# A change to a kernel

A Trainium2 kernel in raw Bass. Each change is traced through the code before it is run; then its result is given, and at the end why.

## The inputs

From the reference program:

~~~python
kernel_name = 'mk_adaln_ffn_d1_seqx_r4_7113fd'
_drawn_inputs = setup_inputs
def setup_inputs(seed: int=0):
    np.random.seed(seed)
    _w = jnp.asarray
    def _rec_inputs():
        import jax
        import jax.numpy as jnp
        _rk = jax.random.key(seed)
        x = -0.000125 + 0.9999 * jax.random.normal(jax.random.fold_in(_rk, 1), (128, 64, 256), jnp.float32)
        _lenS = 64 - jax.random.randint(jax.random.fold_in(_rk, 7), (128,), 0, max(1, 64 // 4) + 1, jnp.int32)
        _lenS2 = 64 - jax.random.randint(jax.random.fold_in(_rk, 8), (128,), 0, max(1, 64 // 4) + 1, jnp.int32)
        cond_1024 = -0.00493535 + 1.00056 * jax.random.normal(jax.random.fold_in(_rk, 11), (128, 256), jnp.float32)
        return (x, cond_1024)
    x, cond_1024 = _rec_inputs()
    def _L0_cond_setup():
        import jax, jax.numpy as jnp
        import numpy as np
        import math
        N, T, D, H = (64, 128, 256, 256)
        key = jax.random.key(seed)
        k1, k2, k3, k4 = jax.random.split(key, 4)
        x = jax.random.normal(k1, (N, T, D), dtype=jnp.float32)
        h0 = jax.random.normal(k2, (N, H), dtype=jnp.float32)
        Wx = jax.random.normal(k3, (D, H), dtype=jnp.float32) / math.sqrt(D)
        Wh = jax.random.normal(k4, (H, H), dtype=jnp.float32) / math.sqrt(H)
        b = jnp.zeros((H,), dtype=jnp.float32)
        return {'x': x, 'h0': h0, 'Wx': Wx, 'Wh': Wh, 'b': b}
    _L0_cond_all = _L0_cond_setup()
    _L0_cond_in = {k: v for k, v in _L0_cond_all.items() if k in ('Wx', 'Wh', 'b')}
    del _L0_cond_all
    def _L0_ffn_setup():
        import jax, jax.numpy as jnp
        import numpy as np
        B, S, D, E = (2, 512, 256, 8)
        key = jax.random.key(seed)
        ks = jax.random.split(key, 5)
        x = jax.random.normal(ks[0], (B, S, D), dtype=jnp.float32)
        router_w = jax.random.normal(ks[1], (E, D), dtype=jnp.float32) * 0.02
        router_b = jnp.zeros((E,), dtype=jnp.float32)
        expert_w = jax.random.normal(ks[2], (E, D, D), dtype=jnp.float32) * 0.02
        expert_b = jnp.zeros((E, D), dtype=jnp.float32)
        return {'x': x, 'router_w': router_w, 'router_b': router_b, 'expert_w': expert_w, 'expert_b': expert_b}
    _L0_ffn_all = _L0_ffn_setup()
    _L0_ffn_in = {k: v for k, v in _L0_ffn_all.items() if k in ('router_w', 'router_b', 'expert_w', 'expert_b')}
    del _L0_ffn_all
    return {'x': x, 'cond_1024': cond_1024, 'L0_cond_Wx': _L0_cond_in['Wx'], 'L0_cond_Wh': _L0_cond_in['Wh'], 'L0_cond_b': _L0_cond_in['b'], 'L0_ffn_router_w': _L0_ffn_in['router_w'], 'L0_ffn_router_b': _L0_ffn_in['router_b'], 'L0_ffn_expert_w': _L0_ffn_in['expert_w'], 'L0_ffn_expert_b': _L0_ffn_in['expert_b']}
def setup_inputs(seed=0):
    import zlib
    import numpy as np
    out = dict(_drawn_inputs(seed))
    spreads = {'L0_cond_b': (0.0, 0.426),
     'L0_ffn_router_b': (0.0, 0.286),
     'L0_ffn_expert_b': (0.0, 0.457)}
    factors = {'cond_1024': 7.126}
    for name, (base, spread) in spreads.items():
        noise = np.random.default_rng([zlib.crc32(name.encode()), seed]).standard_normal(out[name].shape)
        drawn = base * np.exp(spread * noise) if base else spread * noise
        out[name] = jnp.asarray(drawn.astype(out[name].dtype))
    for name, factor in factors.items():
        out[name] = (out[name] * factor).astype(out[name].dtype)
    return out
~~~

## The kernel

This version passes the check below. Lines that stand in the diff are not repeated here, as marked.

~~~python
from contextlib import ExitStack
import concourse.bass as bass
from concourse import mybir
F32 = mybir.dt.float32
F32R = mybir.dt.float32r
BF16 = mybir.dt.bfloat16
U32 = mybir.dt.uint32
ALU = mybir.AluOpType
ACT = mybir.ActivationFunctionType
AX = mybir.AxisListType
P = 128
T = 64
D = 256
KC = D // P
E = 8
NTOK = P * T
GS = 4
NG = T // GS
GW = GS * P
# ... lines 20 to 27 stand in the diff
RW = 2 * D + 16
NT = NTOK // P + E
ROUND = 8388608.0
RB = 8
RP = 4
def later(i):
    return not (isinstance(i, int) and i == 0)
def adaln_moe_kernel(nc, xT, x, cT, Wx, Wh, b, rwT, rb, weT, be, out):
    ctx = ExitStack()
    with ctx:
        def sb(name, shape, dt=F32):
            return ctx.enter_context(nc.sbuf_tensor(name, shape, dt))
        def ps(name, shape, dt=F32):
            return ctx.enter_context(nc.psum_tensor(name, shape, dt))
        def sem(name):
            return ctx.enter_context(nc.semaphore(name))
        srt = nc.dram_tensor("sorted_rows", [ROWS, RW], F32).ap()
        out_rows = out.rearrange("n t d -> (n t) d")
        wx = sb("wx", [P, KC, D])
        wx_hi = sb("wx_hi", [P, KC, D], F32R)
        wx_lo = sb("wx_lo", [P, KC, D], F32R)
        wh = sb("wh", [P, KC, D])
        bias = sb("bias", [P, KC])
        idr = sb("idr", [P, 2 * LW])
        rb_bc = sb("rb_bc", [P, GS, E])
        we = sb("we", [P, KC, E * D])
        we_hi = [sb(f"we_hi{k}", [P, E * D], F32R) for k in range(KC)]
        we_lo = [sb(f"we_lo{k}", [P, E * D], F32R) for k in range(KC)]
        be2 = sb("be2", [2, E * D])
        be_hi = sb("be_hi", [2, E * D], F32R)
        be_t = sb("be_t", [2, E * D])
        be_parts = sb("be_parts", [2, E * D], F32R)
        ones2 = sb("ones2", [2, P], F32R)
# ... lines 61 to 71 stand in the diff
        h0 = sb("h0", [P, KC, P])
        hT = [sb(f"hT{i}", [P, KC, P]) for i in range(GS)]
        rows = [sb(f"rows{i}", [P, GS, RW]) for i in range(NB)]
        lg = sb("lg", [P, GS, E])
        mx = sb("mx", [P, GS])
        dl = sb("dl", [P, GS, E])
        ex = sb("ex", [P, GS, E])
        sm = sb("sm", [P, GS])
        sf = sb("sf", [P, GS])
# ... lines 81 to 101 stand in the diff
        hs_hi = [sb(f"hs_hi{i}", [P, KC, P], F32R) for i in range(RP)]
        hs_lo = [sb(f"hs_lo{i}", [P, KC, P], F32R) for i in range(RP)]
        pre = [[ps(f"pre{i}{j}", [P, GW]) for j in range(KC)] for i in range(2)]
        ptr = [ps(f"ptr{i}", [P, 512]) for i in range(2)]
        pcn = ps("pcn", [P, 512])
# ... lines 107 to 120 stand in the diff
        consts = sem("consts")
        g_chain = sem("g_chain")
        pool_go = sem("pool_go")
        v_chain = sem("v_chain")
        w_ready = sem("w_ready")
        split_ready = sem("split_ready")
        wx_done = sem("wx_done")
        pre_ready = sem("pre_ready")
        h_ready = sem("h_ready")
        tr_ready = sem("tr_ready")
        hn_ready = sem("hn_ready")
        d_ready = sem("d_ready")
        e_ready = sem("e_ready")
        oh_ready = sem("oh_ready")
# ... lines 135 to 144 stand in the diff
        tabp_ready = sem("tabp_ready")
        tab_ready = sem("tab_ready")
        t_in = [sem(f"t_in{i}") for i in range(RB)]
        t_tr = [sem(f"t_tr{i}") for i in range(RP)]
        t_hi = [sem(f"t_hi{i}") for i in range(RP)]
        t_lo = [sem(f"t_lo{i}") for i in range(RP)]
        t_y = [sem(f"t_y{i}") for i in range(RP)]
        t_o = [sem(f"t_o{i}") for i in range(RB)]
        t_out = [sem(f"t_out{i}") for i in range(RB)]
# ... lines 154 to 171 stand in the diff
                if later(i):
# ... lines 173 to 199 stand in the diff
                    if later(i):
                        sp.wait_ge(t_o[q], i)
                    sp.dma_start(tile_in[q][:, :], srt[bass.ds(starts[q], P), :]).then_inc(t_in[q], 16)
# ... lines 203 to 208 stand in the diff
            pool.memset(idr[:, 2 * LW - P:2 * LW], 0.0).then_inc(g_chain, 1)
            pool.memset(tri[:, :], 1.0).then_inc(g_chain, 1)
# ... lines 211 to 239 stand in the diff
                    pool.wait_ge(hn_ready, (NB * i + bs + 1) * GS)
                    pool.wait_ge(xn_in[bs], i * 16 + 16)
                    pool.sem_inc(pool_go, 1)
                    for s in range(GS):
                        pool.indirect_dma_start(
                            out=srt[:, :], out_offset=bass.IndirectOffsetOnAxis(ap=slot[bs][:, s:s + 1], axis=0),
                            in_=rows[bs][:, s, :], in_offset=None).then_inc(scat[bs], 16)
            last_token = pool.to_reg(NTOK - 1)
            with pool.Fori(0, NT // RB) as i:
                for q in range(RB):
                    pool.wait_ge(t_o[q], i + 1)
                    pool.sem_inc(pool_go, 1)
                    pool.indirect_dma_start(
                        out=out_rows, out_offset=bass.IndirectOffsetOnAxis(ap=tile_id[q][:, 0:1], axis=0),
                        in_=tile_out[q][:, :], in_offset=None,
                        bounds_check=last_token, oob_is_err=False).then_inc(t_out[q], 16)
            for q in range(RB):
# ... lines 257 to 262 stand in the diff
            act.dma_start(rb_bc[:, :, :], bass.AP(tensor=rb.tensor, offset=rb.offset,
                                                  ap=[[0, P], [0, GS], [1, E]])).then_inc(r_in, 16)
            act.dma_start(be2[:, :], bass.AP(tensor=be.tensor, offset=be.offset,
# ... lines 266 to 276 stand in the diff
                if s == 0 and later(i):
                    act.wait_ge(scat[bs], i * (16 * GS))
                act.wait_ge(tr_ready, t + 1)
                nc.scalar.copy(rows[bs][:, s, 0:COL_X], ptr[s % 2][:, 0:COL_X]).then_inc(hn_ready, 1)
            def exps(i, bs):
                act.wait_ge(d_ready, NB * i + bs + 1)
                nc.scalar.activation(ex[:, :, :], dl[:, :, :], ACT.Exp).then_inc(e_ready, 1)
            def body(i):
                for bs in range(NB):
                    last = (i, bs - 1) if bs else (i - 1, NB - 1)
                    for s in range(GS):
                        tanh(i, bs, s)
                        if s:
                            store_h(i, bs, s - 1)
                        elif bs or later(i):
                            store_h(*last, GS - 1)
                        if s == 1 and (bs or later(i)):
                            exps(*last)
            body(0)
            with act.Fori(1, NI) as i:
# ... lines 297 to 303 stand in the diff
                    act.wait_ge(t_tr[qp], n + 1)
                    if q >= RP or later(i):
                        act.wait_ge(t_y[qp], n)
                    nc.scalar.copy(hs_hi[qp][:, :, :].rearrange("p k n -> p (k n)"), pt2[qp][:, 0:D]).then_inc(t_hi[qp], 1)
# ... lines 308 to 316 stand in the diff
            dve.wait_ge(wx_in, 16)
            V.tensor_copy(wx_hi[:, :, :], wx[:, :, :]).then_inc(w_ready, 1)
            dve.wait_ge(w_ready, 1)
            V.tensor_tensor(wx_lo[:, :, :], wx[:, :, :], wx_hi[:, :, :].bitcast(F32), ALU.subtract).then_inc(w_ready, 1)
# ... lines 321 to 334 stand in the diff
                    return a[:, :].rearrange("p (s o) -> p s o", o=1).to_broadcast([P, GS, E])
                dve.wait_ge(hn_ready, (g + 1) * GS)
                V.tensor_tensor(lg[:, :, :], rows[bs][:, :, COL_L:COL_L + E], rb_bc[:, :, :], ALU.add).then_inc(v_chain, 1)
                dve.wait_ge(v_chain, c + 1)
                V.reduce_max(mx[:, :], lg[:, :, :], AX.X).then_inc(v_chain, 1)
                dve.wait_ge(v_chain, c + 2)
                V.tensor_tensor(dl[:, :, :], lg[:, :, :], over_e(mx), ALU.subtract).then_inc(d_ready, 1)
                dve.wait_ge(d_ready, g + 1)
                V.scalar_tensor_tensor(out=ea[:, :, :], in0=dl[:, :, :], scalar=0.0, in1=e_m8[:, :, :],
                                       op0=ALU.is_ge, op1=ALU.mult).then_inc(v_chain, 1)
# ... lines 345 to 374 stand in the diff
                V.reciprocal(rows[bs][:, :, COL_W], sm[:, :])
                V.tensor_copy(rows[bs][:, :, COL_ID].bitcast(U32), ids[:, bass.ds(g * GS, GS)]).then_inc(slots_ready, 1)
            def body(i, last=False):
                for bs in range(NB):
                    if bs or later(i):
# ... lines 380 to 419 stand in the diff
                ins.then_inc(h_chain, 1)
# ... lines 421 to 444 stand in the diff
                    dve.wait_ge(t_y[qp], n)
                dve.wait_ge(t_hi[qp], n + 1)
                V.tensor_tensor(hs_lo[qp][:, :, :].rearrange("p k n -> p (k n)"), pt2[qp][:, 0:D],
                                hs_hi[qp][:, :, :].rearrange("p k n -> p (k n)").bitcast(F32),
                                ALU.subtract).then_inc(t_lo[qp], 1)
            def tiles(i):
                low_parts(i, 0)
                for q in range(RB):
                    if q + 1 < RB:
                        low_parts(i, q + 1)
                    qp, n = q % RP, RB // RP * i + q // RP
                    if later(i):
                        dve.wait_ge(t_out[q], i * 16)
                    dve.wait_ge(t_y[qp], n + 1)
                    V.tensor_copy(tile_id[q][:, :], tile_in[q][:, COL_ID:COL_ID + 1].bitcast(U32))
                    V.scalar_tensor_tensor(out=tile_out[q][:, :], in0=py[qp][:, 0:D],
                                           scalar=tile_in[q][:, COL_W:COL_W + 1],
                                           in1=tile_in[q][:, COL_X:COL_X + D],
                                           op0=ALU.mult, op1=ALU.add).then_inc(t_o[q], 1)
            tiles(0)
            with dve.Fori(1, NT // RB) as i:
                tiles(i)
# ... lines 467 to 472 stand in the diff
                mm(pre[ring][j][:, :], wx_hi[:, k, cols], x_hi[ring][:, k, :], start=(k == 0), stop=False, skip_group_check=True)
                mm(pre[ring][j][:, :], wx_lo[:, k, cols], x_hi[ring][:, k, :], start=False, stop=False, skip_group_check=True)
                last = mm(pre[ring][j][:, :], wx_hi[:, k, cols], x_lo[ring][:, k, :], start=False, stop=False, skip_group_check=True)
                if s == GS - 1:
                    last.then_inc(wx_done, 1)
            def recur(i, bs, s, first=False):
                t = NB * GS * i + GS * bs + s
                old = h0 if first else hT[(s - 1) % GS]
                for j in range(KC):
# ... lines 482 to 488 stand in the diff
                t = NB * GS * i + GS * bs + s
                if later(i) or bs or s > 1:
                    pe.wait_ge(hn_ready, t - 1)
                for k in range(KC):
                    last = mm(ptr[s % 2][:, k * P:k * P + LW], hT[s][:, k, :], idr[:, k * LW:(k + 1) * LW],
# ... lines 494 to 522 stand in the diff
            body(0)
            with pe.Fori(1, NI - 1) as i:
                body(i)
            body(NI - 1, last=True)
# ... lines 527 to 538 stand in the diff
                qp, n = q % RP, RB // RP * i + q // RP
                pe.wait_ge(t_in[q], i * 16 + 16)
                if q >= RP or later(i):
                    pe.wait_ge(t_lo[qp], n)
                for k in range(KC):
                    last = nc.tensor.transpose(pt2[qp][:, k * P:(k + 1) * P], tile_in[q][:, k * LW:k * LW + P], idr[:, 0:P])
                last.then_inc(t_tr[qp], 1)
            def product(i, q, at):
                qp, n = q % RP, RB // RP * i + q // RP
                cols = bass.ds(at, D)
                if q >= RP:
                    pe.wait_ge(t_o[q - RP], i + 1)
                elif later(i):
                    pe.wait_ge(t_o[q + RP], i)
                mm(py[qp][:, 0:D], ones2[:, :], be_parts[:, cols], start=True, stop=False, skip_group_check=True)
                pe.wait_ge(t_hi[qp], n + 1)
                for k in range(KC):
                    mm(py[qp][:, 0:D], hs_hi[qp][:, k, :], we_hi[k][:, cols], start=False, stop=False, skip_group_check=True)
                    mm(py[qp][:, 0:D], hs_hi[qp][:, k, :], we_lo[k][:, cols], start=False, stop=False, skip_group_check=True)
                pe.wait_ge(t_lo[qp], n + 1)
                for k in range(KC):
                    last = mm(py[qp][:, 0:D], hs_lo[qp][:, k, :], we_hi[k][:, cols], start=False, stop=(k == KC - 1),
                              skip_group_check=True)
                last.then_inc(t_y[qp], 1)
            def tiles(i):
                matrix_at = column(pe, 1, i, (E - 1) * D)
                turn(i, 0)
                for q in range(RB):
                    if q + 1 < RB:
                        turn(i, q + 1)
                    product(i, q, matrix_at[q])
            tiles(0)
            with pe.Fori(1, NT // RB) as i:
                tiles(i)
def kernel(x, cond_1024, L0_cond_Wx, L0_cond_Wh, L0_cond_b, L0_ffn_router_w, L0_ffn_router_b, L0_ffn_expert_w,
           L0_ffn_expert_b):
    import numpy as np
    import concourse.bacc as bacc
    from concourse.bass_utils import run_bass_kernel_spmd
    def chunks(a):
        a = np.asarray(a)
        return np.ascontiguousarray(a.reshape(KC, P, -1).transpose(1, 0, 2).reshape(P, -1))
    x = np.ascontiguousarray(x)
    xT = np.ascontiguousarray(x.reshape(P, NG, GS, KC, P).transpose(1, 4, 3, 2, 0).reshape(NG, P, KC * GW))
    arrays = {
        "xT": xT,
        "x": x,
        "cT": chunks(np.asarray(cond_1024).T),
        "Wx": chunks(L0_cond_Wx),
        "Wh": chunks(L0_cond_Wh),
        "b": chunks(np.asarray(L0_cond_b).reshape(D, 1)),
        "rwT": chunks(np.asarray(L0_ffn_router_w).T),
        "rb": np.ascontiguousarray(L0_ffn_router_b).reshape(1, E),
        "weT": chunks(np.asarray(L0_ffn_expert_w).transpose(2, 0, 1).reshape(D, E * D)),
        "be": np.ascontiguousarray(L0_ffn_expert_b).reshape(1, E * D),
    }
    nc = bacc.Bacc("TRN2", target_bir_lowering=False, num_devices=1)
    args = [nc.dram_tensor(n, a.shape, mybir.dt.from_np(a.dtype), kind="ExternalInput").ap() for n, a in arrays.items()]
    out = nc.dram_tensor("out", (P, T, D), F32, kind="ExternalOutput").ap()
    adaln_moe_kernel(nc, *args, out)
    r = run_bass_kernel_spmd(nc, [arrays], core_ids=[0])
    return r.results[0]["out"]
~~~

## The check

Each version is built for the chip and then run in the instruction-level simulator with its race detector on. The run must end, and the outputs must be finite and agree with the reference within bounds. A version can fail by a data race, a semaphore race, a deadlock, NaN or inf, wrong values, a read of memory that it has not written, or a refusal by the build. The simulator fills memory that was never written with NaN and refuses most reads of bytes that still belong to an earlier tile.

## Change 1, to the kernel above

~~~diff
--- before.py
+++ after.py
@@ -20,8 +20,7 @@
 NB = 4
 NI = NG // NB
 CAP = NTOK + P
-FILL0 = E * CAP
-ROWS = FILL0 + P
+ROWS = E * CAP
 LW = P + E
 COL_L, COL_H1, COL_X = P, LW, LW + P
 COL_W, COL_ID = COL_X + D, COL_X + D + 1
@@ -61,11 +60,14 @@
         tri = sb("tri", [P, P], BF16)
         ones = sb("ones", [P, P], BF16)
         e_m8 = sb("e_m8", [P, GS, E])
-        e_cap = sb("e_cap", [P, GS, E])
         pid = sb("pid", [P, 1])
-        tile_row = sb("tile_row", [P, E])
+        tile_back = sb("tile_back", [P, 1])
+        e_tiles = sb("e_tiles", [P, E])
+        ones_f = sb("ones_f", [P, P])
+        warm = sb("warm", [P, KC])
         sgn = sb("sgn", [2, 1])
         ids = sb("ids", [P, T], U32)
+        x_first = sb("x_first", [P, KC, GW])
         xg = [sb(f"xg{i}", [P, KC, GW]) for i in range(2)]
         x_hi = [sb(f"x_hi{i}", [P, KC, GW], F32R) for i in range(2)]
         x_lo = [sb(f"x_lo{i}", [P, KC, GW], F32R) for i in range(2)]
@@ -81,21 +83,22 @@
         ea = sb("ea", [P, GS, E])
         ei = sb("ei", [P, GS])
         oh = sb("oh", [P, GS, E], BF16)
-        cum = [sb(f"cum{i}", [P, GS, E], BF16) for i in range(2)]
-        rk = sb("rk", [P, GS, E])
+        oh_sum = sb("oh_sum", [P, E])
+        cum = sb("cum", [P, E])
         rs = sb("rs", [P, GS, E])
         slot = [sb(f"slot{i}", [P, GS], U32) for i in range(NB)]
         filler = sb("filler", [P, RW])
-        fill_at = sb("fill_at", [1, E], U32)
         frac = sb("frac", [P, E])
         scan = [sb(f"scan{i}", [P, E // 2 + E]) for i in range(4)]
         cex = sb("cex", [P, E])
         inl = sb("inl", [P, E])
         inr = sb("inr", [P, E])
+        back = sb("back", [P, E])
         at_row = sb("at_row", [P, E])
         prod = sb("prod", [P, E])
-        tc = [sb(f"tc{i}", [P, 1]) for i in range(4)]
-        tab = sb("tab", [1, 2, P], U32)
+        inl_sum = sb("inl_sum", [P, 1])
+        tile_cols = sb("tile_cols", [P, 2])
+        tab = sb("tab", [2, NT], U32)
         tile_in = [sb(f"tile_in{i}", [P, RW]) for i in range(RB)]
         tile_id = [sb(f"tile_id{i}", [P, 1], U32) for i in range(RB)]
         tile_out = [sb(f"tile_out{i}", [P, D]) for i in range(RB)]
@@ -107,14 +110,19 @@
         prk = ps("prk", [P, 512])
         p_rank = prk[:, 0:GS * E].rearrange("p (s e) -> p s e", s=GS)
         p_cnt = pcn[:, 64:64 + E]
-        p_tab = pcn[0:1, 128:128 + 2 * P].rearrange("p (a n) -> p a n", a=2)
+        p_tab = pcn[0:2, 128:128 + NT]
         py = [pre[0][0], pre[0][1], pre[1][0], pre[1][1]]
         pt2 = [ptr[0], ptr[1], pcn, prk]
+        def acc(i, bs, s, j):
+            bank = (pcn, prk)[j] if bs == 0 and s % 2 and not later(i) else pre[bs % 2][j]
+            return bank[:, s * P:(s + 1) * P]
         wx_in = sem("wx_in")
         wh_in = sem("wh_in")
         b_in = sem("b_in")
         r_in = sem("r_in")
         be_in = sem("be_in")
+        x_first_in = sem("x_first_in")
+        x_rest_in = sem("x_rest_in")
         we_in = sem("we_in")
         xg_in = [sem(f"xg_in{i}") for i in range(2)]
         xn_in = [sem(f"xn_in{i}") for i in range(NB)]
@@ -135,10 +143,11 @@
         rank_ready = sem("rank_ready")
         slots_ready = sem("slots_ready")
         scat = [sem(f"scat{i}") for i in range(NB)]
-        cum_last = sem("cum_last")
+        sum_ready = sem("sum_ready")
+        cum_ready = sem("cum_ready")
         cnt_ready = sem("cnt_ready")
-        fill_ready = sem("fill_ready")
-        filled = [sem(f"filled{i}") for i in range(E + 1)]
+        filled = sem("filled")
+        we_ready = sem("we_ready")
         hi_ready = sem("hi_ready")
         h_chain = sem("h_chain")
         tabc_ready = sem("tabc_ready")
@@ -154,18 +163,13 @@
         block = ctx.enter_context(nc.Block())
         def column(eng, n, i, most):
             return nc.values_load_multi_w_load_instructions(
-                tab[0:1, n, bass.ds(i * RB, RB)], engines=[eng.engine], min_val=0, max_val=most,
+                tab[n:n + 1, bass.ds(i * RB, RB)], engines=[eng.engine], min_val=0, max_val=most,
                 skip_runtime_bounds_check_because="the table holds nothing else")[1]
-        def fill_behind(eng, first):
-            eng.wait_ge(fill_ready, 1)
-            for e in range(first, E, 2):
-                start = eng.value_load(fill_at[0:1, e:e + 1], min_val=0, max_val=FILL0 - P)
-                eng.dma_start(srt[bass.ds(start, P), :], filler[:, :]).then_inc(filled[e], 16)
         @block.sync
         def _(sp):
             def load_group(i, bs):
-                if later(i) or bs > 1:
-                    sp.wait_ge(split_ready, NB * i + bs - 1)
+                if later(i) or bs > 2:
+                    sp.wait_ge(split_ready, NB * i + bs - 2)
                 sp.dma_start(xg[bs % 2][:, :, :].rearrange("p k n -> p (k n)"),
                              xT[NB * i + bs, :, :]).then_inc(xg_in[bs % 2], 16)
             def load_rows(i, bs):
@@ -173,27 +177,28 @@
                     sp.wait_ge(scat[bs], i * (16 * GS))
                 sp.dma_start(rows[bs][:, :, COL_X:COL_X + D],
                              x[:, bass.ds((NB * i + bs) * GS, GS), :]).then_inc(xn_in[bs], 16)
-            sp.dma_start(wx[:, :, :].rearrange("p k n -> p (k n)"), Wx).then_inc(wx_in, 16)
-            load_group(0, 0)
+            first = xT[0, :, :].rearrange("p (k n) -> p k n", k=KC)
+            sp.dma_start(x_first[:, :, 0:P], first[:, :, 0:P]).then_inc(x_first_in, 16)
             sp.dma_start(h0[:, :, :].rearrange("p k n -> p (k n)"), cT).then_inc(wh_in, 16)
+            sp.dma_start(x_first[:, :, P:GW], first[:, :, P:GW]).then_inc(x_rest_in, 16)
             load_group(0, 1)
             load_rows(0, 0)
             def body(i):
                 for bs in range(0 if later(i) else 2, NB):
                     load_group(i, bs)
                     load_rows(*((i, bs - 1) if bs else (i - 1, NB - 1)))
+                    if not later(i):
+                        sp.wait_ge(consts, 1)
+                        for e in range((bs - 2) * E // 2, (bs - 1) * E // 2):
+                            sp.dma_start(srt[e * CAP:e * CAP + P, :], filler[:, :]).then_inc(filled, 16)
             body(0)
-            sp.wait_ge(consts, 1)
-            sp.dma_start(srt[FILL0:ROWS, :], filler[:, :]).then_inc(filled[E], 16)
             with sp.Fori(1, NI) as i:
                 body(i)
             load_rows(NI - 1, NB - 1)
-            fill_behind(sp, 0)
+            sp.wait_ge(filled, 16 * E)
             sp.wait_ge(tab_ready, 1)
             for bs in range(NB):
                 sp.wait_ge(scat[bs], NI * 16 * GS)
-            for e in range(E + 1):
-                sp.wait_ge(filled[e], 16)
             def tiles(i):
                 starts = column(sp, 0, i, ROWS - P)
                 for q in range(RB):
@@ -203,6 +208,7 @@
             tiles(0)
             with sp.Fori(1, NT // RB) as i:
                 tiles(i)
+        WE_PARTS = 2
         @block.gpsimd
         def _(pool):
             pool.memset(idr[:, 0:P], 0.0).then_inc(g_chain, 1)
@@ -211,29 +217,42 @@
             pool.memset(filler[:, :], 0.0).then_inc(g_chain, 1)
             pool.memset(ones[:, :], 1.0)
             pool.memset(ones2[:, :].bitcast(F32), 1.0)
-            pool.memset(cum[0][:, 0, :], 0.0)
+            pool.memset(ones_f[:, :], 1.0)
             for bs in range(NB):
                 pool.memset(rows[bs][:, :, COL_ID + 1:RW], 0.0)
             pool.iota(e_m8[:, :, :], pattern=[[0, GS], [1, E]], base=-E, channel_multiplier=0,
                       allow_small_or_imprecise_dtypes=True)
-            pool.iota(e_cap[:, :, :], pattern=[[0, GS], [CAP, E]], base=0, channel_multiplier=0,
+            pool.iota(cum[:, :], pattern=[[CAP // P, E]], base=1, channel_multiplier=0,
                       allow_small_or_imprecise_dtypes=True)
+            pool.iota(e_tiles[:, :], pattern=[[CAP // P, E]], base=1, channel_multiplier=0,
+                      allow_small_or_imprecise_dtypes=True).then_inc(g_chain, 1)
             pool.iota(pid[:, :], pattern=[[0, 1]], base=0, channel_multiplier=1,
                       allow_small_or_imprecise_dtypes=True)
             pool.iota(sgn[:, :], pattern=[[0, 1]], base=1, channel_multiplier=-2,
                       allow_small_or_imprecise_dtypes=True)
-            pool.iota(tile_row[:, :], pattern=[[CAP, E]], base=-FILL0, channel_multiplier=P,
+            pool.iota(tile_back[:, :], pattern=[[0, 1]], base=-P, channel_multiplier=-P,
                       allow_small_or_imprecise_dtypes=True)
             for a in scan:
                 pool.memset(a[:, 0:E // 2], 0.0)
             pool.iota(ids[:, :], pattern=[[1, T]], base=0, channel_multiplier=T)
-            pool.wait_ge(g_chain, 4)
+            pool.wait_ge(g_chain, 5)
+            pool.tensor_scalar(e_tiles[:, :], e_tiles[:, :], (P - 1) / (2.0 * P), None, ALU.subtract)
             pool.iota(filler[:, COL_ID:COL_ID + 1].bitcast(U32), pattern=[[0, 1]], base=NTOK, channel_multiplier=0)
             for at in (0, 2 * LW - P):
                 pool.affine_select(out=idr[:, at:at + P], in_=idr[:, at:at + P], compare_op=ALU.not_equal, fill=1.0,
                                    base=0, pattern=[[-1, P]], channel_multiplier=1)
             pool.affine_select(out=tri[:, :], in_=tri[:, :], compare_op=ALU.is_gt, fill=0.0,
                                base=0, pattern=[[1, P]], channel_multiplier=-1).then_inc(consts, 1)
+            pool.wait_ge(we_in, 16)
+            for k in range(KC):
+                for n in range(WE_PARTS):
+                    cols = slice(n * (E * D // WE_PARTS), (n + 1) * (E * D // WE_PARTS))
+                    pool.tensor_copy(we_hi[k][:, cols], we[:, k, cols]).then_inc(we_ready, 1)
+                for n in range(WE_PARTS):
+                    cols = slice(n * (E * D // WE_PARTS), (n + 1) * (E * D // WE_PARTS))
+                    pool.wait_ge(we_ready, 2 * WE_PARTS * k + n + 1)
+                    pool.tensor_tensor(we_lo[k][:, cols], we[:, k, cols], we_hi[k][:, cols].bitcast(F32),
+                                       ALU.subtract).then_inc(we_ready, 1)
             with pool.Fori(0, NI) as i:
                 for bs in range(NB):
                     pool.wait_ge(slots_ready, NB * i + bs + 1)
@@ -257,6 +276,7 @@
                 pool.wait_ge(t_out[q], 16 * (NT // RB))
         @block.scalar
         def _(act):
+            act.dma_start(wx[:, :, :].rearrange("p k n -> p (k n)"), Wx).then_inc(wx_in, 16)
             act.dma_start(wh[:, :, :].rearrange("p k n -> p (k n)"), Wh).then_inc(wh_in, 16)
             act.dma_start(bias[:, :], b).then_inc(b_in, 16)
             act.dma_start(idr[:, P:P + KC * E], rwT).then_inc(r_in, 16)
@@ -266,11 +286,12 @@
                                              ap=[[0, 2], [1, E * D]])).then_inc(be_in, 16)
             act.dma_start(we[:, :, :].rearrange("p k m -> p (k m)"), weT).then_inc(we_in, 16)
             act.wait_ge(b_in, 16)
+            nc.scalar.activation(warm[:, :], bias[:, :], ACT.Tanh)
             def tanh(i, bs, s):
                 t = NB * GS * i + GS * bs + s
                 for j in range(KC):
                     act.wait_ge(pre_ready, KC * t + j + 1)
-                    nc.scalar.activation(hT[s][:, j, :], pre[bs % 2][j][:, s * P:(s + 1) * P], ACT.Tanh,
+                    nc.scalar.activation(hT[s][:, j, :], acc(i, bs, s, j), ACT.Tanh,
                                          bias=bias[:, j:j + 1]).then_inc(h_ready, 1)
             def store_h(i, bs, s):
                 t = NB * GS * i + GS * bs + s
@@ -297,7 +318,6 @@
                 body(i)
             store_h(NI - 1, NB - 1, GS - 1)
             exps(NI - 1, NB - 1)
-            fill_behind(act, 1)
             def tiles(i):
                 for q in range(RB):
                     qp, n = q % RP, RB // RP * i + q // RP
@@ -308,9 +328,8 @@
             tiles(0)
             with act.Fori(1, NT // RB) as i:
                 tiles(i)
-        WE_PARTS = 4
-        CHOOSE = 8
-        RK = CHOOSE + 3
+        CHOOSE = 4
+        RK = CHOOSE + 2
         @block.vector
         def _(dve):
             V = nc.vector
@@ -321,14 +340,14 @@
             def split(i, bs):
                 g = NB * i + bs
                 ring = bs % 2
-                dve.wait_ge(xg_in[ring], (NB // 2 * i + bs // 2 + 1) * 16)
-                if later(i) or bs > 1:
-                    dve.wait_ge(wx_done, g - 1)
+                dve.wait_ge(xg_in[ring], (NB // 2 * i + bs // 2 + ring) * 16)
+                if later(i) or bs > 2:
+                    dve.wait_ge(wx_done, g - 2)
                 V.tensor_copy(x_hi[ring][:, :, :], xg[ring][:, :, :]).then_inc(hi_ready, 1)
-                dve.wait_ge(hi_ready, g + 1)
+                dve.wait_ge(hi_ready, g)
                 V.tensor_tensor(x_lo[ring][:, :, :], xg[ring][:, :, :], x_hi[ring][:, :, :].bitcast(F32),
                                 ALU.subtract).then_inc(split_ready, 1)
-            def route_choose(i, bs):
+            def route_choose(i, bs, last=False):
                 g = NB * i + bs
                 c = RK * g
                 def over_e(a):
@@ -345,30 +364,26 @@
                 dve.wait_ge(v_chain, c + 3)
                 V.tensor_reduce(ei[:, :], ea[:, :, :], AX.X, ALU.min).then_inc(v_chain, 1)
                 dve.wait_ge(v_chain, c + 4)
-                V.tensor_tensor(oh[:, :, :], e_m8[:, :, :], over_e(ei), ALU.is_equal).then_inc(v_chain, 1)
-                dve.wait_ge(v_chain, c + 5)
-                for s in range(1, GS):
-                    add = V.tensor_tensor(cum[bs % 2][:, s, :], cum[bs % 2][:, s - 1, :], oh[:, s - 1, :], ALU.add)
-                    if s < GS - 1:
-                        add.then_inc(v_chain, 1)
-                        dve.wait_ge(v_chain, c + 5 + s)
-                    else:
-                        add.then_inc(oh_ready, 1)
-                        dve.wait_ge(oh_ready, g + 1)
-                V.tensor_tensor(cum[1 - bs % 2][:, 0, :], cum[bs % 2][:, GS - 1, :], oh[:, GS - 1, :],
-                                ALU.add).then_inc(v_chain, 1)
-            def route_place(i, bs):
+                V.tensor_tensor(oh[:, :, :], e_m8[:, :, :], over_e(ei), ALU.is_equal).then_inc(oh_ready, 1)
+                if not last:
+                    dve.wait_ge(oh_ready, g + 1)
+                    V.tensor_reduce(oh_sum[:, :], oh[:, :, :].rearrange("p s e -> p e s"), AX.X,
+                                    ALU.add).then_inc(sum_ready, 1)
+            def route_place(i, bs, last=False):
                 g = NB * i + bs
                 c = RK * g + CHOOSE
                 dve.wait_ge(rank_ready, g + 1)
-                V.tensor_tensor(rk[:, :, :], p_rank, e_cap[:, :, :], ALU.add).then_inc(v_chain, 1)
+                V.tensor_tensor(rs[:, :, :], p_rank, oh[:, :, :], ALU.mult).then_inc(v_chain, 1)
+                if not last:
+                    dve.wait_ge(sum_ready, g + 1)
+                    if later(i) or bs:
+                        dve.wait_ge(cum_ready, g)
+                    V.tensor_tensor(cum[:, :], cum[:, :], oh_sum[:, :], ALU.add).then_inc(cum_ready, 1)
                 dve.wait_ge(v_chain, c + 1)
-                V.tensor_tensor(rs[:, :, :], rk[:, :, :], oh[:, :, :], ALU.mult).then_inc(v_chain, 1)
-                dve.wait_ge(v_chain, c + 2)
                 V.reduce_sum(sf[:, :], rs[:, :, :], AX.X)
                 dve.wait_ge(e_ready, g + 1)
                 V.reduce_sum(sm[:, :], ex[:, :, :], AX.X).then_inc(v_chain, 1)
-                dve.wait_ge(v_chain, c + 3)
+                dve.wait_ge(v_chain, c + 2)
                 if later(i):
                     dve.wait_ge(scat[bs], i * (16 * GS))
                 V.tensor_copy(slot[bs][:, :], sf[:, :])
@@ -380,40 +395,28 @@
                         before = (i, bs - 1) if bs else (i - 1, NB - 1)
                         route_choose(*before)
                         route_place(*before)
-                    if not later(i):
-                        split_experts(bs)
                     if bs < NB - 2:
                         split(i, bs + 2)
                     elif not last:
                         split(i + 1, bs + 2 - NB)
-            def split_experts(part):
-                if part == 0:
-                    dve.wait_ge(be_in, 16)
-                    dve.wait_ge(consts, 1)
-                    V.tensor_copy(be_hi[:, :], be2[:, :])
-                    V.tensor_scalar(be_t[:, :], be2[:, :], pid[0:2, 0:1], None, ALU.mult).then_inc(w_ready, 1)
-                    dve.wait_ge(w_ready, 3)
-                    V.scalar_tensor_tensor(out=be_parts[:, :], in0=be_hi[:, :].bitcast(F32), scalar=sgn[:, 0:1],
-                                           in1=be_t[:, :], op0=ALU.mult, op1=ALU.add)
-                else:
-                    dve.wait_ge(we_in, 16)
-                    for n in range(WE_PARTS * (part - 1) // (NB - 1), WE_PARTS * part // (NB - 1)):
-                        k, at = divmod(n * (KC * E * D // WE_PARTS), E * D)
-                        cols = slice(at, at + KC * E * D // WE_PARTS)
-                        V.tensor_copy(we_hi[k][:, cols], we[:, k, cols]).then_inc(w_ready, 1)
-                        dve.wait_ge(w_ready, 4 + n)
-                        V.tensor_tensor(we_lo[k][:, cols], we[:, k, cols], we_hi[k][:, cols].bitcast(F32), ALU.subtract)
-            split(0, 0)
+                    if bs == 0 and not later(i):
+                        split_bias()
+            def split_bias():
+                dve.wait_ge(be_in, 16)
+                V.tensor_copy(be_hi[:, :], be2[:, :])
+                V.tensor_scalar(be_t[:, :], be2[:, :], pid[0:2, 0:1], None, ALU.mult).then_inc(w_ready, 1)
+                dve.wait_ge(w_ready, 3)
+                V.scalar_tensor_tensor(out=be_parts[:, :], in0=be_hi[:, :].bitcast(F32), scalar=sgn[:, 0:1],
+                                       in1=be_t[:, :], op0=ALU.mult, op1=ALU.add).then_inc(w_ready, 1)
             split(0, 1)
+            dve.wait_ge(consts, 1)
             dve.wait_ge(r_in, 32)
             body(0)
             with dve.Fori(1, NI - 1) as i:
                 body(i)
             body(NI - 1, last=True)
-            route_choose(NI - 1, NB - 1)
-            route_place(NI - 1, NB - 1)
-            dve.wait_ge(cnt_ready, 1)
-            V.tensor_tensor(fill_at[:, :], p_cnt[0:1, :], e_cap[0:1, 0, :], ALU.add).then_inc(fill_ready, 1)
+            route_choose(NI - 1, NB - 1, last=True)
+            route_place(NI - 1, NB - 1, last=True)
             chain = [0]
             def link(ins):
                 chain[0] += 1
@@ -421,24 +424,26 @@
                 dve.wait_ge(h_chain, chain[0])
             H = E // 2
             whole = [a[:, H:H + E] for a in scan]
-            link(V.tensor_scalar(frac[:, :], p_cnt, 1.0 / P, (P - 1) / (2.0 * P), ALU.mult, ALU.add))
+            dve.wait_ge(cnt_ready, 1)
+            V.tensor_scalar(back[:, :], p_cnt, tile_back[:, 0:1], None, ALU.add)
+            link(V.scalar_tensor_tensor(out=frac[:, :], in0=p_cnt, scalar=1.0 / P, in1=e_tiles[:, :],
+                                        op0=ALU.mult, op1=ALU.subtract))
             link(V.tensor_scalar(whole[0], frac[:, :], ROUND, ROUND, ALU.add, ALU.subtract))
             for n in range(3):
                 link(V.tensor_tensor(whole[n + 1], whole[n], scan[n][:, H - (1 << n):H - (1 << n) + E], ALU.add))
             cin = whole[3]
             V.tensor_scalar(inl[:, :], cin, pid[:, 0:1], None, ALU.is_le)
             link(V.tensor_tensor(cex[:, :], cin, whole[0], ALU.subtract))
-            V.reduce_sum(tc[1][:, :], inl[:, :], AX.X)
             V.scalar_tensor_tensor(out=inr[:, :], in0=cex[:, :], scalar=pid[:, 0:1], in1=inl[:, :],
                                    op0=ALU.is_le, op1=ALU.subtract)
-            link(V.scalar_tensor_tensor(out=at_row[:, :], in0=cex[:, :], scalar=float(-P), in1=tile_row[:, :],
+            V.reduce_sum(inl_sum[:, :], inl[:, :], AX.X)
+            link(V.scalar_tensor_tensor(out=at_row[:, :], in0=cex[:, :], scalar=float(P), in1=back[:, :],
                                         op0=ALU.mult, op1=ALU.add))
-            V.tensor_scalar(tc[3][:, :], tc[1][:, :], float(E - 1), float(D), ALU.min, ALU.mult)
+            V.tensor_scalar(tile_cols[:, 1:2], inl_sum[:, :], float(E - 1), float(D), ALU.min, ALU.mult)
             link(V.tensor_tensor(prod[:, :], at_row[:, :], inr[:, :], ALU.mult))
-            link(V.reduce_sum(tc[0][:, :], prod[:, :], AX.X))
-            V.tensor_scalar(tc[2][:, :], tc[0][:, :], float(FILL0), None, ALU.add).then_inc(tabc_ready, 1)
+            V.reduce_sum(tile_cols[:, 0:1], prod[:, :], AX.X).then_inc(tabc_ready, 1)
             dve.wait_ge(tabp_ready, 1)
-            V.tensor_copy(tab[:, :, :], p_tab).then_inc(tab_ready, 1)
+            V.tensor_copy(tab[:, :], p_tab).then_inc(tab_ready, 1)
             def low_parts(i, q):
                 qp, n = q % RP, RB // RP * i + q // RP
                 if q >= RP or later(i):
@@ -467,6 +472,12 @@
         @block.tensor
         def _(pe):
             mm = nc.tensor.matmul
+            def project_first(s):
+                cols = slice(s * P, (s + 1) * P)
+                for j in range(KC):
+                    for k in range(KC):
+                        mm(acc(0, 0, s, j), wx[:, k, j * P:(j + 1) * P], x_first[:, k, cols],
+                           start=(k == 0), stop=False, skip_group_check=True)
             def project(ring, s):
                 j, k = s // KC, s % KC
                 cols = slice(j * P, (j + 1) * P)
@@ -482,7 +493,7 @@
                     for k in range(KC):
                         if j == 0 and not first:
                             pe.wait_ge(h_ready, KC * t - 1 + k)
-                        last = mm(pre[bs % 2][j][:, s * P:(s + 1) * P], wh[:, k, j * P:(j + 1) * P], old[:, k, :],
+                        last = mm(acc(i, bs, s, j), wh[:, k, j * P:(j + 1) * P], old[:, k, :],
                                   start=False, stop=(k == KC - 1), skip_group_check=True)
                     last.then_inc(pre_ready, 1)
             def after(i, bs, s):
@@ -494,29 +505,40 @@
                               start=(k == 0), stop=(k == KC - 1), skip_group_check=True)
                 last.then_inc(tr_ready, 1)
             def rank(i, bs):
-                pe.wait_ge(oh_ready, NB * i + bs + 1)
+                g = NB * i + bs
+                pe.wait_ge(oh_ready, g + 1)
                 mm(p_rank, tri[:, :], oh[:, :, :], start=True, stop=False, skip_group_check=True)
-                mm(p_rank, ones[:, :], cum[bs % 2][:, :, :], start=False, stop=True, skip_group_check=True).then_inc(rank_ready, 1)
+                for s in range(GS - 1):
+                    mm(p_rank[:, s + 1:, :], ones[:, :],
+                       oh[:, s, :].rearrange("p (o e) -> p o e", o=1).to_broadcast([P, GS - 1 - s, E]),
+                       start=False, stop=False, skip_group_check=True)
+                if later(i) or bs:
+                    pe.wait_ge(cum_ready, g)
+                mm(p_rank, ones_f[:, :], cum[:, :].rearrange("p (o e) -> p o e", o=1).to_broadcast([P, GS, E]),
+                   start=False, stop=True, skip_group_check=True).then_inc(rank_ready, 1)
             def body(i, last=False):
                 for bs in range(NB):
                     before = (i, bs - 1) if bs else (i - 1, NB - 1)
                     started = bs > 0 or later(i)
                     for s in range(GS):
                         recur(i, bs, s, first=not started and s == 0)
+                        if not started and s + 1 < GS:
+                            if s == 0:
+                                pe.wait_ge(x_rest_in, 16)
+                            project_first(s + 1)
                         if s:
                             after(i, bs, s - 1)
                         elif started:
                             after(*before, GS - 1)
                         if not (last and bs == NB - 1):
                             if s == 0:
-                                pe.wait_ge(split_ready, NB * i + bs + 2)
+                                pe.wait_ge(split_ready, NB * i + bs + 1)
                             project(1 - bs % 2, s)
-                        if s == 1 and started:
+                        if s == (2 if last and bs == NB - 1 else 1) and started:
                             rank(*before)
-            pe.wait_ge(w_ready, 2)
-            pe.wait_ge(split_ready, 1)
-            for s in range(GS):
-                project(0, s)
+            pe.wait_ge(wx_in, 16)
+            pe.wait_ge(x_first_in, 16)
+            project_first(0)
             pe.wait_ge(wh_in, 32)
             pe.wait_ge(consts, 1)
             pe.wait_ge(r_in, 32)
@@ -527,12 +549,13 @@
             pe.wait_ge(h_ready, KC * T)
             after(NI - 1, NB - 1, GS - 1)
             rank(NI - 1, NB - 1)
-            pe.wait_ge(v_chain, RK * (NG - 1) + CHOOSE)
-            mm(p_cnt, ones[:, :], cum[0][:, 0, :], start=True, stop=True, skip_group_check=True).then_inc(cnt_ready, 1)
+            for s in range(GS):
+                mm(p_cnt, ones[:, :], oh[:, s, :], start=(s == 0), stop=False, skip_group_check=True)
+            mm(p_cnt, ones_f[:, :], cum[:, :], start=False, stop=True, skip_group_check=True).then_inc(cnt_ready, 1)
             pe.wait_ge(tabc_ready, 1)
-            mm(p_tab[:, 0, :], tc[2][:, :], idr[:, 0:P], start=True, stop=True, skip_group_check=True)
-            mm(p_tab[:, 1, :], tc[3][:, :], idr[:, 0:P], start=True, stop=True,
-               skip_group_check=True).then_inc(tabp_ready, 1)
+            mm(p_tab, tile_cols[:, :], idr[:, 0:NT], start=True, stop=True, skip_group_check=True).then_inc(tabp_ready, 1)
+            pe.wait_ge(w_ready, 4)
+            pe.wait_ge(we_ready, 4 * WE_PARTS)
             pe.wait_ge(tab_ready, 1)
             pe.wait_ge(hn_ready, T)
             def turn(i, q):
~~~

### Trace

1. Inventory, in diff order.
- Constants: `ROWS = E * CAP`; FILL0 gone.
- SBUF: new `tile_back`, `e_tiles`, `ones_f`, `warm`, `x_first`, `oh_sum`, `back`, `inl_sum`, `tile_cols`; single fp32 `cum`; `tab` is now [2, NT].
- PSUM: `p_tab` on partitions 0-1 of pcn; `acc()` puts s=1,3 of group 0 in pcn/prk.
- Semaphores: x_first_in, x_rest_in, sum_ready, cum_ready, we_ready, one `filled`.
- SP: first group loaded apart, split_ready waits shifted, eight filler DMAs.
- Pool: new iotas, g_chain 5, expert split.
- ACT: Wx load, warm Tanh, fill_behind gone.
- DVE: split counts, RK=6, CHOOSE=4, new table arithmetic.
- PE: project_first, new rank, p_cnt and p_tab.

2. Row layout. CAP=8320, CAP//P=65. `cum` starts at 65e+1 on every partition, so the `ones_f` product gives 128(65e+1)=8320e+128. Expert e's tokens begin 128 rows into its region. The filler DMA writes `srt[e * CAP:e * CAP + P, :]`, just before them. The most a region holds is 128+8192=CAP, so the scatters and the filler never overlap.

3. Rank. `tri` counts earlier partitions at the same s. For s=0,1,2 the `ones` products add oh[s] to slices s+1..3, widths 24, 16, 8, against broadcasts [P,3,8], [P,2,8], [P,1,8]. The first matmul starts over all 32 columns, so the rest accumulate. Multiplying by oh picks the slot, which now includes the base; dropping `e_cap` loses nothing. Both operands are bf16 in one kind and fp32 in the other.

4. Ordering of cum and oh. PE rank g waits `cum_ready, g`. DVE adds to cum after `rank_ready, g+1`, so PE has finished reading. g=0 reads the iota after consts, and DVE also waits consts before body. g=15 waits cum_ready 15, and updates g=0..14 supply 15. oh is rewritten only after route_place has waited on rank_ready. The last call skips the update, and p_cnt adds the four oh slices to that cum: 8320e+128+count.

5. v_chain. The increments are lg 1, mx 2, ea 3, ei 4, while oh goes to oh_ready. Place adds rs and sm, making 6. Waits c+1..c+4 and then c+1, c+2 match RK=6. No external wait on v_chain survives in the changed PE code.

6. Table arithmetic. e_tiles=65e+1-127/256; frac=count/128+127/256. Count 0 gives 0.496 to 0; count 1 gives 0.504 to 1; count 127 gives 1.488 to 1; 128 gives 1.496 to 1; 129 gives 1.504 to 2. This is the ceiling. at_row=end-128(j+1), with j=pid-cex. The earliest start is at least 8320e+1, inside the filler. The largest is 58240+128+8192-128=66432=ROWS-P. Unused tiles give row 0, all filler, whose ids are NTOK and are skipped by bounds_check. So no unwritten srt row is read.

7. DVE chain order. `back` and frac follow cnt_ready. inl is followed by the linked cex before inr and inl_sum read it. inr and inl_sum precede the linked at_row; prod is linked before the final reduction. tabc_ready sits on the last write of tile_cols. Each same-engine read therefore has a wait behind it on that or a later instruction.

8. Table move. lhsT [128,2] with idr[:,0:72] gives [2,72] at pcn columns 128-199, all within the bank. The identity occupies idr 0:128, and rwT lands at 128:144. p_cnt was read before tabc_ready. Does reading `tab[1:2, ...]` from partition 1 break a rule? It is a sequencer load of one partition's words; the Trainium skill states no limit on this, so it stays a small unproven point.

9. Group 0 banks. Could `start=True` destroy a partial sum or collide with ACT?
- project_first(0) and recur(0) finish pre[0][j] columns 0:128; project_first(1) goes to pcn/prk.
- recur(1) waits h_ready 1 and 2, so both tanh reads of s=0 are over before project_first(2) restarts pre[0][j].
- recur(2) waits h_ready 3 and 4 before project_first(3) restarts pcn/prk.
- recur(0,1,0) waits h_ready 7 and 8 before pre[0] is projected for group 2 and before rank(0,0) starts prk.
The PSUM page says first_mm clears bits, not data, and every cleared group is complete. ACT uses the same `acc`, so banks agree.

10. First inputs. project_first(0) reads wx and x_first 0:P after wx_in and x_first_in. The others follow x_rest_in. h0 and Wh are the two parts of wh_in 32. The xT layout is (k, s, token), matching `"p (k n) -> p k n"`.

11. Shifted counts. Group g is now split number g.
- load g waits g-2: g=3 waits 1, g=15 waits 13.
- xg_in ring 0: g=2 waits 16, g=4 waits 32, g=14 waits 112. Ring 1: g=1 waits 16, g=15 waits 128.
- wx_done: project g is increment g, and split g waits g-2.
- hi_ready waits g. PE waits split_ready g+1 for group g+1; the maximum is 15, and 15 arrive.
The removed `w_ready, 2` on PE is covered because DVE, a strict FIFO, writes wx_lo before the first split_ready.

12. Pool. g_chain has five increments before wait 5, which covers the filler, identities, tri and e_tiles. The we_ready waits are 1, 2 and then 5, 6; the copies reach 1, 2 and 5, 6, all on one engine. The total is 8=4*WE_PARTS, which PE awaits. The pool operands are all SBUF. `WE_PARTS = 2` is set before either block function uses it. PE also awaits w_ready 4, set by be_parts.

13. Filler. bs=2 issues e=0..3 and bs=3 e=4..7, after consts. SP waits 16*8, the full total, so partial engine increments cannot pass it. The scat waits remain before any tile is loaded.

14. Deadlock? The last rank moved to s=2 needs oh, which needs hn_ready 60, stored at ACT's s=0. ACT's exps needs only d_ready, ahead of rank. The pool's weight split depends only on we_in. No cycle closes.

15. Space. The large buffers sum to about 195,300 bytes, x_first included, and small ones add under 3 KiB; about 208 KiB is usable, leaving more than 10 KiB.

16. Weighing. No fault was met. The riskiest new access is project_first restarting banks that ACT has just read, closed by `pe.wait_ge(h_ready, KC * t - 1 + k)`. The remaining doubt is the partition-1 table load. The forecast is a pass.

Verdict before the run: it passes the check (chance of passing: 86 in 100).

### Result

The version passed the check.

## Why change 1 passed

A near version failed with a data race:

~~~text
PsumBankConflict: PSUM bank conflict (core 0): Activation READ(pre00) and the earlier PE WRITE(pre00) both use PSUM bank 0, partitions 0-31, and nothing orders them: the earlier instruction is PE instruction #10 and engine Activation is only synchronized with PE instructions through #6.
Prior Instruction I-1589 :  PE Matmult out=[dt.float32@pre00_set+128:[[512, 128], [1, 128]]] in=[dt.float32@x_first_set+640:[[1024, 128], [1, 128]], dt.float32@wx_set+256:[[512, 128], [1, 128]]] start_tensor_calc=False stop_tensor_calc=False tile_size=(128, 128) tile_position=(0, 0) 
[cut]
~~~

From that version to this one (the hunks that bear on the fault; 4 others are left out):

~~~diff
--- before.py
+++ after.py
@@ -114,4 +114,7 @@
         py = [pre[0][0], pre[0][1], pre[1][0], pre[1][1]]
         pt2 = [ptr[0], ptr[1], pcn, prk]
+        def acc(i, bs, s, j):
+            bank = (pcn, prk)[j] if bs == 0 and s % 2 and not later(i) else pre[bs % 2][j]
+            return bank[:, s * P:(s + 1) * P]
         wx_in = sem("wx_in")
         wh_in = sem("wh_in")
@@ -288,5 +292,5 @@
                 for j in range(KC):
                     act.wait_ge(pre_ready, KC * t + j + 1)
-                    nc.scalar.activation(hT[s][:, j, :], pre[bs % 2][j][:, s * P:(s + 1) * P], ACT.Tanh,
+                    nc.scalar.activation(hT[s][:, j, :], acc(i, bs, s, j), ACT.Tanh,
                                          bias=bias[:, j:j + 1]).then_inc(h_ready, 1)
             def store_h(i, bs, s):
@@ -467,5 +477,5 @@
                 for j in range(KC):
                     for k in range(KC):
-                        mm(pre[0][j][:, cols], wx[:, k, j * P:(j + 1) * P], x_first[:, k, cols],
+                        mm(acc(0, 0, s, j), wx[:, k, j * P:(j + 1) * P], x_first[:, k, cols],
                            start=(k == 0), stop=False, skip_group_check=True)
             def project(ring, s):
@@ -484,5 +494,5 @@
                         if j == 0 and not first:
                             pe.wait_ge(h_ready, KC * t - 1 + k)
-                        last = mm(pre[bs % 2][j][:, s * P:(s + 1) * P], wh[:, k, j * P:(j + 1) * P], old[:, k, :],
+                        last = mm(acc(i, bs, s, j), wh[:, k, j * P:(j + 1) * P], old[:, k, :],
                                   start=False, stop=(k == KC - 1), skip_group_check=True)
                     last.then_inc(pre_ready, 1)
~~~

The weak place is group 0, where PE projects step `s + 1` while ACT still reads step `s`. `recur` finishes column block `j` and increments `pre_ready`, and ACT starts its Tanh. PE goes on to `project_first(s + 1)` with no wait on `h_ready`.

In the near version that projection wrote `pre[0][j][:, cols]`, the bank under ACT's read. The message names a PE write to `pre00` at offset 128, so s=1, j=0; the `wx` offset 256 makes it k=1. Counting matmuls alone, #10 is that one and #6 is the last `recur` matmul for j=0, whose `pre_ready` releases the first Tanh. That the read is the s=0 Tanh is likely, since the message prints no columns for the read. Disjoint columns do not help: the PSUM page counts a collision by bank and quadrant, and the message does too.

Here `bank = (pcn, prk)[j] if bs == 0 and s % 2 and not later(i) else pre[bs % 2][j]` puts s=1 and s=3 in other banks. A bank returns two steps later. By then `pe.wait_ge(h_ready, KC * t - 1 + k)` in `recur` has waited for 1 and 2 before `project_first(2)`, and 3 and 4 before `project_first(3)`. `acc` is used in all three places, so ACT reads the bank that PE filled.

The trace in hindsight. Step 9 decided it: it walked the alternating banks and the h_ready values 1 to 4, 7 and 8, and all recount correctly. One step has false words. Step 14 says the weight split "depends only on we_in"; in Pool's program it also stands behind `pool.wait_ge(g_chain, 5)` and has its own `we_ready` waits. Pool's own earlier instructions satisfy those, so the conclusion stands. The pass settles, for the build and the simulator, step 8's doubt about loading `tab` from partition 1, and step 15's estimate that the buffers fit. The same load on a chip is not run.

To carry over. When a change lets PE project the next step while ACT reads the current one, compare the PSUM banks and not the columns. Then find the wait that orders ACT's last read before PE's next write to each reused bank.
